# A change to a kernel

A Trainium2 kernel in raw Bass. Each change is traced through the code before it is run; then its result is given, and at the end why.

## The inputs

From the reference program:

~~~python
kernel_name = 'mk_seq_postln_d1_jaxref_r8_549e9b'
_drawn_inputs = setup_inputs
def setup_inputs(seed: int=0):
    np.random.seed(seed)
    _w = jnp.asarray
    def _L0_attn_setup():
        import jax, jax.numpy as jnp
        import numpy as np
        HEAD_NUM = 16
        NEG_BIG = 1000000.0
        key = jax.random.key(seed)
        ks = jax.random.split(key, 5)
        E = 128
        B, S = (1, 512)
        x = jax.random.normal(ks[0], (B, S, E), dtype=jnp.float32)
        W1 = jax.random.normal(ks[1], (E, 3 * E), dtype=jnp.float32) * (1.0 / np.sqrt(E))
        b1 = jax.random.normal(ks[2], (3 * E,), dtype=jnp.float32) * 0.02
        Wp = jax.random.normal(ks[3], (E, E), dtype=jnp.float32) * (1.0 / np.sqrt(E))
        bp = jax.random.normal(ks[4], (E,), dtype=jnp.float32) * 0.02
        return {'x': x, 'W1': W1, 'b1': b1, 'Wp': Wp, 'bp': bp}
    _L0_attn_in = _L0_attn_setup()
    def _L0_ffn_setup():
        import jax, jax.numpy as jnp
        import numpy as np
        DIM = 128
        def _reference_tuple_inner(x, W_r, W_k, W_v, mu_r, mu_k):
            B, T, C = x.shape
            x_prev = jnp.concatenate([jnp.zeros((B, 1, C), x.dtype), x[:, :-1, :]], axis=1)
            xr = mu_r * x + (1.0 - mu_r) * x_prev
            xk = mu_k * x + (1.0 - mu_k) * x_prev
            r = jax.nn.sigmoid(jnp.einsum('btc,dc->btd', xr, W_r))
            k = jnp.einsum('btc,dc->btd', xk, W_k)
            k_act = jnp.square(jax.nn.relu(k))
            out = r * jnp.einsum('btc,dc->btd', k_act, W_v)
            new_state = x[:, -1, :]
            return (out, new_state)
        key = jax.random.key(seed)
        ks = jax.random.split(key, 6)
        B, T, C = (8, 256, DIM)
        x = jax.random.normal(ks[0], (B, T, C), dtype=jnp.float32)
        s = 1.0 / np.sqrt(C)
        W_r = jax.random.uniform(ks[1], (C, C), jnp.float32, -s, s)
        W_k = jax.random.uniform(ks[2], (C, C), jnp.float32, -s, s)
        W_v = jax.random.uniform(ks[3], (C, C), jnp.float32, -s, s)
        mu_r = jax.random.uniform(ks[4], (C,), jnp.float32)
        mu_k = jax.random.uniform(ks[5], (C,), jnp.float32)
        return {'x': x, 'W_r': W_r, 'W_k': W_k, 'W_v': W_v, 'mu_r': mu_r, 'mu_k': mu_k}
    _L0_ffn_in = _L0_ffn_setup()
    _d = {'L0_attn_x': _L0_attn_in['x'], 'L0_attn_W1': _L0_attn_in['W1'], 'L0_attn_b1': _L0_attn_in['b1'], 'L0_attn_Wp': _L0_attn_in['Wp'], 'L0_attn_bp': _L0_attn_in['bp'], 'L0_ffn_W_r': _L0_ffn_in['W_r'], 'L0_ffn_W_k': _L0_ffn_in['W_k'], 'L0_ffn_W_v': _L0_ffn_in['W_v'], 'L0_ffn_mu_r': _L0_ffn_in['mu_r'], 'L0_ffn_mu_k': _L0_ffn_in['mu_k']}
    _x0 = _d['L0_attn_x']
    _d['L0_attn_x'] = jax.random.normal(jax.random.fold_in(jax.random.key(seed), 1), (16, 512, 128), dtype=_x0.dtype)
    del _x0
    return _d
def setup_inputs(seed=0):
    import zlib
    import numpy as np
    out = dict(_drawn_inputs(seed))
    spreads = {}
    factors = {'L0_attn_b1': 3.065, 'L0_attn_bp': 2.784, 'L0_ffn_W_r': 3.182, 'L0_ffn_mu_r': 6.298}
    for name, (base, spread) in spreads.items():
        noise = np.random.default_rng([zlib.crc32(name.encode()), seed]).standard_normal(out[name].shape)
        drawn = base * np.exp(spread * noise) if base else spread * noise
        out[name] = jnp.asarray(drawn.astype(out[name].dtype))
    for name, factor in factors.items():
        out[name] = (out[name] * factor).astype(out[name].dtype)
    return out
~~~

## The kernel

This version passes the check below. Parts that the changes do not touch are left out, as marked.

~~~python
from contextlib import ExitStack
import concourse.bass as bass
from concourse import mybir
F32 = mybir.dt.float32
BF16 = mybir.dt.bfloat16
ACT = mybir.ActivationFunctionType
ALU = mybir.AluOpType
AX_X = mybir.AxisListType.X
P = 128
BATCH, SEQ, E = 16, 512, 128
HEADS, DH = 16, 8
PAIRS = HEADS // 2
BLK = 128
HROWS = 64
QBLK = 64
NQBLK = SEQ // QBLK
TT = SEQ // P
CHUNKS = 5
GROUPS = 2 * CHUNKS
BANKS = 3
QUARTET = 4
TERMS = 6 * DH
MROWS = 2
PARTS = 3
SLOTS = 6
COPIES = ((0, PARTS), (PARTS, 2), (PARTS + 2, 1))
MAXIMA = QUARTET * NQBLK
LOADED = 16 * 2 * 2
EPS = 1e-5
MASKED = -1e30
SCALE = DH ** -0.5
C_IDENT, C_DUP, C_MASK, C_END = 0, 128, 256, 320
OFFSET = {"X": 3, "A": 2, "S": 1, "T": 0, "D": -1, "E": -2, "F": -3}
FIRST_STEP, LAST_STEP = -3, 17
SPARE_USES = {
    ("X", "xT"): (6, 1),
    ("A", "q"): (0, 1), ("A", "k"): (1, 1),
    ("S", "v"): (9, 0), ("S", "max0"): (6, 0),
    ("T", "max1"): (1, 0), ("T", "sums0"): (8, 1),
    ("D", "sums1"): (2, 0), ("D", "attnT"): (3, 0), ("D", "project"): (4, 0), ("D", "hT"): (8, 0),
    ("E", "key"): (2, 1), ("E", "gate"): (5, 0), ("E", "value"): (7, 0),
}
LATE = ("T", "D", "E", "F")
EARLY_OPS = (("k", 0), ("xT", 1))
LEAD = 0
def bank(n):
    return n % BANKS
def bank_free(n):
    return n - BANKS + 1
def active(stage, b):
    return 0 <= b + OFFSET[stage] < BATCH
def before(stage, b):
    return min(max(b + OFFSET[stage], 0), BATCH)
def late(b, g):
    t = GROUPS * b + g + LEAD
    return t // GROUPS, t % GROUPS
FINISHED = {("project", BATCH - 1), ("hT", BATCH - 1), ("key", BATCH - 1), ("gate", BATCH - 1), ("value", BATCH - 1),
            ("gate", BATCH - 2), ("value", BATCH - 2)}
MOVED = {("sums1", BATCH - 1): (1, 1), ("attnT", BATCH - 1): (2, 1), ("key", BATCH - 2): (2, 0)}
# ... lines 60 to 62 left out
    return 1 if (use, n) in EARLY_OPS else 0
def spare_order():
    order = {}
    for b in range(FIRST_STEP, LAST_STEP + 1):
        for g in range(GROUPS):
            for place in range(2):
                due = [(stage, use, frame) for (stage, use), at in SPARE_USES.items()
                       for frame, fg in [late(b, g) if stage in LATE else (b, g)]
                       if MOVED.get((use, before(stage, frame)), at) == (fg, place) and active(stage, frame)]
                assert len(due) <= 1, due
                order[b, g, place] = [(stage, use, before(stage, frame)) for stage, use, frame in due
                                      if (use, before(stage, frame)) not in FINISHED]
    return order
ORDER = spare_order()
def shifted(b, g, by):
    at = GROUPS * b + g + by
    return at // GROUPS, at % GROUPS, 0
def spare_counts():
    counts, used = {}, {}
    for uses in ORDER.values():
        for _, use, n in uses:
            k = spare_bank(use, n)
            counts[use, n] = used.get(k, 0)
            used[k] = counts[use, n] + 1
    return counts
COUNTS = spare_counts()
# ... lines 89 to 95 left out
def max_chunk(c):
    wide = SEQ - QBLK * c
    if c in (0, CHUNKS - 1):
        return [(NQBLK - 1 - c, 0, wide)]
    return [(NQBLK - 1 - c, 0, wide), (c - 1, wide, SEQ - wide)]
def half_of(i, hh):
    return hh ^ (i % 2)
def block_program(nc, x, W1, b1, Wp, bp, Wr, Wk, Wv, mu_r, mu_k, consts, out):
    with ExitStack() as ctx:
        def sb(name, shape, dt=F32):
            return ctx.enter_context(nc.sbuf_tensor(name, shape, dt))
        def ps(name, shape):
            return ctx.enter_context(nc.psum_tensor(name, shape, F32))
        def sem(name):
            return ctx.enter_context(nc.semaphore(name))
        cst = sb("cst", [P, C_END])
        ident = cst[:, C_IDENT:C_IDENT + P]
        dup = sb("dup", [P, P], BF16)
        qmask = sb("qmask", [P, 2, QBLK], BF16)
        w1 = sb("w1", [E, 3 * E])
        w1p = sb("w1p", [E, 3, E])
        wff = sb("wff", [E, 3, E])
        wffT = sb("wffT", [E, 3, E])
        wp = sb("wp", [E, E])
        bp_row = sb("bp_row", [1, E])
        ones = sb("ones", [1, P])
        one_rows = sb("one_rows", [MROWS, SEQ], BF16)
        bias = sb("bias", [P, 2 * E])
        vcol = sb("vcol", [E, 1])
        mus = sb("mus", [P, 2])
        half_power = sb("half_power", [P, TT])
        xa = sb("xa", [P, TT, E])
        xT = sb("xT", [P, BANKS, SEQ])
        qk_rest = sb("qk_rest", [P, 2, SEQ])
        qk_parts = sb("qk_parts", [P, 2 * (SLOTS - 1), SEQ], BF16)
# ... lines 131 to 140 left out
        attnT = sb("attnT", [E, SEQ])
# ... lines 142 to 149 left out
        hT = sb("hT", [P, SEQ + 1])
# ... lines 151 to 154 left out
        ksq = sb("ksq", [P, SEQ])
        gate = sb("gate", [P, SEQ])
# ... lines 157 to 166 left out
        tps = ps("tps", [P, BANKS, SEQ])
        sps = ps("sps", [P, BANKS, SEQ])
        ops = ps("ops", [P, SEQ])
        spare = ps("spare", [P, SEQ])
        d_parts = nc.dram_tensor("d_parts", (2, 2, 2, PAIRS, DH, SLOTS, SEQ), BF16, kind="Internal").ap()
        d_max = nc.dram_tensor("d_max", (2, MROWS, 2, MAXIMA, QBLK), BF16, kind="Internal").ap()
        w1_in = sem("w1_in")
        consts_in = sem("consts_in")
        biases_in = sem("biases_in")
        weights_in = sem("weights_in")
# ... lines 177 to 179 left out
        setup_pe = sem("setup_pe")
        setup_act = sem("setup_act")
        setup_dve = sem("setup_dve")
        armed = sem("armed")
        xa_in = sem("xa_in")
        xres_in = sem("xres_in")
        spare_written = [sem("spare_written"), sem("ops_written"), sem("sps_written")]
        spare_read = [sem("spare_read"), sem("ops_read"), sem("sps_read")]
# ... lines 188 to 222 left out
        finish = {name: sem("finish_" + name) for name in (
            "project", "y", "stats", "moments", "rstd", "h", "hT", "hT_copied", "step", "mix_k", "mix_r", "key", "relu",
            "ksq", "gate", "gate_copied", "value", "gated", "z", "stats2", "moments2", "rstd2", "result")}
        gate_written = sem("gate_written")
        gate_copied = sem("gate_copied")
        value_written = sem("value_written")
        gated_done = sem("gated_done")
        def wait(eng, semaphore, value):
            if value > 0:
                eng.wait_ge(semaphore, value)
        def is_written(eng, use, n, taken=None):
            if 0 <= n < BATCH and spare_bank(use, n) != taken:
                eng.wait_ge(spare_written[spare_bank(use, n)], COUNTS[use, n] + 1)
        def is_read(eng, use, n, taken=None):
            if 0 <= n < BATCH and spare_bank(use, n) != taken:
                eng.wait_ge(spare_read[spare_bank(use, n)], COUNTS[use, n] + 1)
        def part(i, t):
            return qk_parts[:, t if i == 0 else 2 * PARTS - 1 - t, :]
        spares = [spare, ops, sps[:, 0]]
        def run_steps(step):
            for b in range(FIRST_STEP, LAST_STEP + 1):
                step(b)
        block = ctx.enter_context(nc.Block())
        LAST = BATCH - 1
        HALF = SEQ // 2
        first_banks = [spare, sps[:, 1]]
        gate_banks = [tps[:, 0], tps[:, 1]]
        value_banks = [tps[:, 2], sps[:, 2]]
        def tiles_of(half):
            return range(2 * half, 2 * half + 2)
        def load_operand(queue, par, half, qk_i, hh):
            prs = slice(QUARTET * half, QUARTET * half + QUARTET)
            r = HROWS * hh
            queue.dma_start((qop, kop)[qk_i][r:r + TERMS, par, prs, :],
                            d_parts[par, qk_i, hh, prs].rearrange("p d s n -> (d s) p n")).then_inc(ops_in[half], 16)
        def parts_apart(w):
            apart = SLOTS - w
            return qk_parts[:, 0:2 * apart].rearrange("r (k t) n -> r k t n", k=2)[:, :, 0:w]
        @block.sync
        def _(sp):
            sp.dma_start(xa[:], x[0].rearrange("(t p) e -> p t e", p=P)).then_inc(xa_in, 16)
            sp.dma_start(cst[:], consts).then_inc(consts_in, 16)
            sp.dma_start(w1[:], W1).then_inc(w1_in, 16)
            for dst, src in (
                (wp[:], Wp),
                (wff[:, 0, :], Wr), (wff[:, 1, :], Wk), (wff[:, 2, :], Wv),
                (bp_row[:], bp.rearrange("(o n) -> o n", o=1)),
                (mus[:, 0:1], mu_r.rearrange("(n o) -> n o", o=1)),
                (mus[:, 1:2], mu_k.rearrange("(n o) -> n o", o=1)),
            ):
                sp.dma_start(dst, src).then_inc(weights_in, 16)
            def load_max(par, half, count):
                wait(sp, max_split, count + 1)
                sp.dma_start(d_max[half].rearrange("i h r q -> r i h q"),
                             negmax_parts[:].rearrange("r i (h q) -> r i h q", h=2)).then_inc(max_out, 16)
                wait(sp, max_out, 16 * (count + 1))
                for hh in range(2):
                    r = HROWS * hh + TERMS
                    for odd in range(2):
                        sp.dma_start(qop[r:r + MROWS, par, QUARTET * half + odd:QUARTET * half + QUARTET:2, :],
                                     d_max[half, :, half_of(odd, hh)].rearrange(
                                         "i (p o a) q -> o i p (a q)", o=2, a=NQBLK)[odd])\
                            .then_inc(max_in[half], 16)
            def step(b):
# ... lines 287 to 296 left out
                        load_operand(sp, other, 1, 1, hh)
                if active("T", b):
                    load_max(par, 1, 2 * before("T", b) + 1)
                if active("X", b) and before("X", b) > 0:
                    is_written(sp, "xT", before("X", b) - 1)
                    sp.dma_start(xa[:], x[b + OFFSET["X"]].rearrange("(t p) e -> p t e", p=P)).then_inc(xa_in, 16)
                if active("A", b) and before("A", b) == 0:
                    for i in range(2):
                        sp.wait_ge(qk_split, i + 1)
# ... lines 306 to 340 left out
        @block.tensor
        def _(pe):
            def setup_rest():
                pe.wait_ge(weights_in, 16 * 7)
                for i in range(3):
                    last = nc.tensor.transpose(tps[:, 0, E * i:E * i + E], wff[:, i, :], ident)
                last.then_inc(setup_pe, 1)
                pe.wait_ge(biases_in, 16 * 5)
                nc.tensor.matmul(tps[:, 1, 0:E], ones[:], bp_row[:], start=True, stop=False)
                nc.tensor.matmul(tps[:, 1, 0:E], bias[:, 2:3].to_broadcast([E, P]), wp[:], start=False, stop=True)\
                    .then_inc(setup_pe, 1)
            def rowmax_transpose(spare, par, half):
                src = rowmax[:, par, QUARTET * half:QUARTET * half + QUARTET, :].rearrange("p a b -> p (a b)")
                return nc.tensor.transpose(spare[0:MAXIMA, 0:P], src, ident)
            def tokens_by_weights(spare, tokensT, weights):
                for t in range(TT):
                    last = nc.tensor.matmul(spare[:, P * t:P * t + P], tokensT[:, P * t:P * t + P], weights,
                                            start=True, stop=True)
                return last
            def spare_use(use, n):
                k, par = spare_bank(use, n), n % 2
                spare = spares[k]
                wait(pe, spare_read[k], COUNTS[use, n])
                if k == 2:
                    pe.wait_ge(s_reduced, 4 * GROUPS * BATCH)
                if use == "xT":
                    wait(pe, xa_in, 16 * (n + 1))
                    if n == 0:
                        pe.wait_ge(consts_in, 16)
                    for t in range(TT):
                        last = nc.tensor.transpose(spare[:, P * t:P * t + P], xa[:, t, :], ident)
                elif use in ("q", "k"):
                    is_read(pe, "xT", n, k)
                    if n == 0:
                        pe.wait_ge(setup_dve, "qk".index(use) + 1)
                    last = nc.tensor.matmul(spare[:], w1p[:, "qk".index(use), :], xT[:, n % BANKS], start=True, stop=True)
                elif use == "v":
                    is_read(pe, "xT", n, k)
                    if n == 0:
                        pe.wait_ge(setup_dve, 3)
                    last = tokens_by_weights(spare, xT[:, n % BANKS], w1p[:, 2, :])
                elif use == "max0":
                    wait(pe, s_reduced, 4 * GROUPS * n + 2 * GROUPS)
                    last = rowmax_transpose(spare, par, 0)
                elif use == "max1":
                    wait(pe, s_reduced, 4 * GROUPS * (n + 1))
                    last = rowmax_transpose(spare, par, 1)
                elif use in ("sums0", "sums1"):
                    half = int(use[-1])
                    wait(pe, o_copied, 2 * n + half + 1)
                    for t in range(TT):
                        last = nc.tensor.transpose(spare[:, P * t:P * t + P], osum[:, half, P * t:P * t + P], ident)
                elif use == "attnT":
                    is_read(pe, "sums0", n, k)
                    is_read(pe, "sums1", n, k)
                    for t in range(TT):
                        last = nc.tensor.transpose(spare[:, P * t:P * t + P],
                                                   attn[:, t].rearrange("q h d -> q (h d)"), ident)
                elif use == "project":
                    is_read(pe, "attnT", n, k)
                    last = tokens_by_weights(spare, attnT, wp[:])
                elif use == "hT":
                    wait(pe, h_done, n + 1)
                    for t in range(TT):
                        last = nc.tensor.transpose(spare[:, P * t:P * t + P], h[:, par, t, :], ident)
                elif use == "key":
                    wait(pe, mixed_done, 2 * n + 1)
                    last = nc.tensor.matmul(spare[:], wffT[:, 1, :], mixed[:, 1, :], start=True, stop=True)
                elif use == "gate":
                    wait(pe, mixed_done, 2 * n + 2)
                    last = tokens_by_weights(spare, mixed[:, 0, :], wffT[:, 0, :])
                elif use == "value":
                    wait(pe, ksq_done, n + 1)
                    last = tokens_by_weights(spare, ksq, wffT[:, 2, :])
                last.then_inc(spare_written[k], 1)
            def t_chunks(batch, g, i):
                n, par = 4 * GROUPS * batch + 4 * g + i, batch % 2
                half, c = divmod(g, CHUNKS)
                if n == 0:
                    pe.wait_ge(setup_act, 2)
                    pe.wait_ge(kop_ones, 16 * 2)
                if c == 0 and i == 0:
                    wait(pe, max_in[half], 64 * (batch + 1))
                wait(pe, exp_done, bank_free(n + 1))
                chunks = [exp_chunk(c, i), exp_chunk(c, i + 1)]
                for j in range(len(chunks[0])):
                    for k in range(2):
                        t, hh, a, off, w = chunks[k][j]
                        pair = QUARTET * half + t
                        r = slice(HROWS * hh, HROWS * hh + TERMS + MROWS)
                        last = nc.tensor.matmul(tps[:, bank(n + k), off:off + w],
                                                kop[r, par, pair, BLK * a:BLK * a + BLK],
                                                qop[r, par, pair, BLK * a:SEQ], start=True, stop=True)
                        if j == len(chunks[0]) - 1:
                            last.then_inc(t_done, 1)
            def s_masks(batch, g, i):
                n = 4 * GROUPS * batch + 4 * g + i
                half, c = divmod(g, CHUNKS)
                wait(pe, s_reduced, bank_free(n + 1))
                if n == 0:
                    pe.wait_ge(setup_dve, 4)
                blocks = max_chunk(c)
                for k in range(2):
                    r = slice(HROWS * k, HROWS * k + QBLK)
# ... lines 445 to 511 left out
            def by_weights(bank, half, tokensT, weights):
                for i, t in enumerate(tiles_of(half)):
                    last = nc.tensor.matmul(bank[:, P * i:P * i + P], tokensT[:, P * t:P * t + P], weights,
                                            start=True, stop=True)
                return last
            is_read(pe, "attnT", LAST)
            for half in range(2):
                by_weights(first_banks[half], half, attnT, wp[:]).then_inc(finish["project"], 1)
            wait(pe, mixed_done, 2 * LAST)
            tokens_by_weights(sps[:, 2], mixed[:, 0, :], wffT[:, 0, :]).then_inc(gate_written, 1)
            wait(pe, ksq_done, LAST)
            tokens_by_weights(sps[:, 0], ksq, wffT[:, 2, :]).then_inc(value_written, 1)
            for half in range(2):
                pe.wait_ge(finish["h"], half + 1)
                for i, t in enumerate(tiles_of(half)):
                    last = nc.tensor.transpose(first_banks[half][:, P * i:P * i + P], h[:, LAST % 2, t, :], ident)
                last.then_inc(finish["hT"], 1)
            def finish_key(half):
                pe.wait_ge(finish["mix_k"], half + 1)
                nc.tensor.matmul(first_banks[half][:, 0:HALF], wffT[:, 1, :],
                                 mixed[:, 1, HALF * half:HALF * half + HALF], start=True, stop=True)\
                    .then_inc(finish["key"], 1)
            def finish_gate(half):
                pe.wait_ge(finish["mix_r"], half + 1)
                by_weights(gate_banks[half], half, mixed[:, 0, :], wffT[:, 0, :]).then_inc(finish["gate"], 1)
            def finish_value(half):
                pe.wait_ge(finish["ksq"], half + 1)
                if half == 1:
                    pe.wait_ge(gate_copied, 1)
                by_weights(value_banks[half], half, ksq, wffT[:, 2, :]).then_inc(finish["value"], 1)
            finish_key(0)
            finish_gate(0)
            finish_key(1)
            finish_value(0)
            finish_gate(1)
            finish_value(1)
        @block.scalar
        def _(act):
            for i in range(2):
                for hh in range(2):
                    act.dma_start(bias[HROWS * hh:HROWS * hh + HROWS, i:i + 1],
                                  b1.rearrange("(p h i d o) -> h i p d o", h=2, i=3, d=DH, o=1)[hh, i])\
                        .then_inc(biases_in, 16)
            act.dma_start(bias[:, 2:3], b1.rearrange("(a i d o) -> i a d o", i=3, d=DH, o=1)[2]).then_inc(biases_in, 16)
            act.wait_ge(ones_ready, 1)
            for hh in range(2):
                r = HROWS * hh + TERMS
                act.dma_start(kop[r:r + MROWS].rearrange("r a p n -> r (a p) n"),
                              one_rows[:].unsqueeze(1).to_broadcast([MROWS, 2 * PAIRS, SEQ])).then_inc(kop_ones, 16)
            act.wait_ge(biases_in, 16 * 5)
            def setup_rest():
                act.wait_ge(setup_pe, 1)
                nc.scalar.copy(wffT[:, 0:2].rearrange("p a b -> p (a b)"), tps[:, 0, 0:2 * E])
                nc.scalar.activation(wffT[:, 2, :], tps[:, 0, 2 * E:3 * E], ACT.Copy, scale=0.5).then_inc(setup_act, 1)
                act.wait_ge(setup_pe, 2)
                nc.scalar.copy(bias[:, E:2 * E], tps[:, 1, 0:E]).then_inc(setup_act, 1)
            def spare_use(use, n):
                if use in ("sums0", "sums1", "project", "value"):
                    return
                k, par = spare_bank(use, n), n % 2
                spare = spares[k]
                if use in ("max0", "max1"):
                    wait(act, max_split, 2 * n + int(use[-1]))
                is_written(act, use, n)
                if use == "xT":
                    ins = nc.scalar.copy(xT[:, n % BANKS], spare[:])
                elif use == "v":
                    if n == 0:
                        act.wait_ge(vop_cleared, 2)
                    wait(act, pv_done, GROUPS * (n - 1))
                    places = vop[:, par].rearrange("k t p h (c d) -> k (t p) (h c) d", d=DH)
                    ins = nc.scalar.copy(places[:, :, 0:6:5, :],
                                         spare[:].rearrange("k (a h d) -> k a h d", h=2, d=DH))
                elif use == "attnT":
                    ins = nc.scalar.copy(attnT[:], spare[:])
                elif use in ("q", "k"):
                    i = "qk".index(use)
                    if n == 1:
                        act.wait_ge(first_out[1], 48)
                    wait(act, parts_out, 48 * (n - 1))
                    nc.scalar.activation(part(i, 0), spare[:], ACT.Identity, bias=bias[:, i:i + 1])\
                        .then_inc(qk_high, 1)
                    return
                elif use in ("max0", "max1"):
                    ins = nc.scalar.activation(negmax[:], spare[0:MAXIMA, 0:P], ACT.Copy, scale=-1.0)
                elif use == "hT":
                    wait(act, mixed_done, 2 * n)
                    ins = nc.scalar.copy(hT[:, 1:SEQ + 1], spare[:])
                elif use == "key":
                    wait(act, ksq_done, n)
                    ins = nc.scalar.activation(krelu[:], spare[:], ACT.Relu)
                elif use == "gate":
                    is_read(act, "value", n - 1, k)
                    ins = nc.scalar.activation(gate[:], spare[:], ACT.Tanh, scale=0.5)
                ins.then_inc(spare_read[k], 1)
# ... lines 607 to 618 left out
            def split_middle(n, i):
                is_read(act, "qk"[i], n)
                nc.scalar.copy(part(i, 1), qk_rest[:, i, :]).then_inc(qk_middle, 1)
# ... lines 622 to 660 left out
        def _(dve):
            nc.vector.memset(one_rows[:], 1.0).then_inc(ones_ready, 1)
            nc.vector.memset(ones[:], 1.0)
            nc.vector.memset(hT[:, 0:1], 0.0)
            nc.vector.memset(half_power[:], -0.5).then_inc(armed, 1)
            dve.wait_ge(w1_in, 16)
            for i in range(3):
                order = "c (h p d) -> c h p d" if i < 2 else "c (p h d) -> c h p d"
                nc.vector.tensor_copy(
                    w1p[:, i, :].rearrange(order, h=2, d=DH),
                    w1[:].rearrange("c (p h i d) -> c i h p d", h=2, i=3, d=DH)[:, i]).then_inc(setup_dve, 1)
            dve.wait_ge(consts_in, 16)
            nc.vector.tensor_copy(dup[:], cst[:, C_DUP:C_DUP + P])
            for j in range(2):
                last = nc.vector.tensor_copy(qmask[:, j, :], cst[:, C_MASK:C_MASK + QBLK])
            last.then_inc(setup_dve, 1)
            dve.wait_ge(biases_in, 16 * 5)
            def reduce_chunk(batch, g, i):
                n, par = 4 * GROUPS * batch + 4 * g + i, batch % 2
                half, c = divmod(g, CHUNKS)
                wait(dve, s_done, n + 1)
                for a, off, w in max_chunk(c):
                    last = nc.vector.reduce_max(rowmax[:, par, QUARTET * half + i, a:a + 1],
                                                sps[:, bank(n), off:off + w], axis=AX_X)
                last.then_inc(s_reduced, 1)
# ... lines 686 to 693 left out
            def spare_use(use, n):
                if use not in ("q", "k", "sums0", "sums1", "project", "value"):
                    return
                k = spare_bank(use, n)
                spare = spares[k]
                if use in ("q", "k"):
                    i = "qk".index(use)
                    wait(dve, qk_high, 2 * n + i + 1)
                    wait(dve, qk_split, 2 * (n - 1) + i + 1)
                    last = nc.vector.scalar_tensor_tensor(qk_rest[:, i, :], spare[:], bias[:, i:i + 1], part(i, 0),
                                                          ALU.add, ALU.subtract)
                elif use in ("sums0", "sums1"):
                    half = int(use[-1])
                    is_written(dve, use, n)
                    is_written(dve, "attnT", n - 1, k)
                    tiles = spare[:].rearrange("q (t r s h d) -> q s t r h d", t=TT, r=QUARTET, s=2, h=2)
                    nc.vector.reciprocal(inv[:, half], tiles[:, 1, :, :, :, 0]).then_inc(inv_done, 1)
                    wait(dve, inv_done, 2 * n + half + 1)
                    for t in range(TT):
                        last = nc.vector.tensor_tensor(
                            attn[:, t, DH * half:DH * half + DH].rearrange("q (r h) d -> q r h d", h=2),
                            tiles[:, 0, t], inv[:, half, t].unsqueeze(3).to_broadcast([P, QUARTET, 2, DH]), ALU.mult)
                elif use == "project":
                    wait(dve, xbias_done, n + 1)
                    is_written(dve, use, n)
                    last = nc.vector.tensor_tensor(y[:].rearrange("p t e -> p (t e)"), spare[:],
                                                   xbias[:].rearrange("p t e -> p (t e)"), ALU.add)
                elif use == "value":
                    wait(dve, z_done, n)
                    is_read(dve, "gate", n, k)
                    is_written(dve, use, n)
                    last = nc.vector.scalar_tensor_tensor(gated[:], gate[:], 1.0, spare[:], ALU.add, ALU.mult)
                last.then_inc(spare_read[k], 1)
# ... lines 727 to 831 left out
        def _(pool):
# ... lines 833 to 839 left out
            def mask_group(batch, g):
                wait(pool, exp_done, 4 * GROUPS * batch + 4 * g + 4)
                for _, _, _, off, _ in exp_chunk(g % CHUNKS, 0):
                    v = probs[:, g % 2, :, off:off + BLK]
                    last = nc.gpsimd.affine_select(out=v, in_=v, compare_op=ALU.is_ge, fill=0.0, base=0,
                                                   pattern=[[0, QUARTET], [1, BLK]], channel_multiplier=-1)
                last.then_inc(masked, 1)
            def split_low(n, i):
                wait(pool, qk_middle, 2 * n + i + 1)
                nc.gpsimd.tensor_tensor(part(i, 2), qk_rest[:, i, :], part(i, 1), ALU.subtract).then_inc(qk_split, 1)
            def split_max(n, half):
                m = 2 * n + half
                is_read(pool, ("max0", "max1")[half], n)
                wait(pool, max_out, 16 * m)
                nc.gpsimd.tensor_scalar(negmax_parts[:, 0, :], negmax[:], 1.0, 0.0, ALU.mult, ALU.add).then_inc(max_high, 1)
                wait(pool, max_high, m + 1)
                nc.gpsimd.tensor_tensor(negmax_parts[:, 1, :], negmax[:], negmax_parts[:, 0, :], ALU.subtract)\
                    .then_inc(max_split, 1)
            def inverse_deviation(i, n, done_moments, done_eps, done_rstd):
                wait(pool, done_moments, n + 1)
                nc.gpsimd.tensor_scalar(vareps[:, i, :], moments[:, i, :, 1], EPS, None, ALU.add).then_inc(done_eps, 1)
                wait(pool, done_eps, n + 1)
                nc.gpsimd.tensor_tensor(rstd[:, i, :], vareps[:, i, :], half_power[:], ALU.pow).then_inc(done_rstd, 1)
            def mix_step(n):
                is_read(pool, "hT", n)
                nc.gpsimd.tensor_tensor(step_d[:], hT[:, 1:SEQ + 1], hT[:, 0:SEQ], ALU.subtract)\
                    .then_inc(step_done, 1)
            def mix_sum(n, i):
                wait(pool, step_done if i == 1 else mixed_done, n + 1 if i == 1 else 2 * n + 1)
                nc.gpsimd.tensor_scalar(scaled[:], step_d[:], mus[:, i:i + 1], None, ALU.mult).then_inc(scaled_done, 1)
                wait(pool, scaled_done, 2 * n + 2 - i)
                nc.gpsimd.tensor_tensor(mixed[:, i, :], scaled[:], hT[:, 0:SEQ], ALU.add).then_inc(mixed_done, 1)
            def step(b):
                for g in range(GROUPS):
# ... lines 874 to 876 left out
                    if tg == 1 and active("F", tb) and before("F", tb) < LAST - 1:
                        inverse_deviation(1, before("F", tb), moments2_done, vareps2_done, rstd2_done)
                    for half, use in enumerate(("max0", "max1")):
                        for _, due, n in ORDER.get(shifted(b, g, -1), []):
                            if due == use:
                                split_max(n, half)
                    if g in (2, 3) and active("A", b):
                        split_low(before("A", b), g - 2)
                    if tg == 2 and active("D", tb):
                        n = before("D", tb)
                        if n == 0:
                            pool.wait_ge(setup_act, 2)
                        wait(pool, xres_in, 16 * (n + 1))
                        is_read(pool, "project", n - 1)
                        nc.gpsimd.tensor_tensor(xbias[:], xres[:],
                                                bias[:, E:2 * E].unsqueeze(1).to_broadcast([P, TT, E]),
                                                ALU.add).then_inc(xbias_done, 1)
                    if tg == 4 and active("E", tb) and before("E", tb) < LAST:
                        n = before("E", tb)
                        is_read(pool, "key", n)
                        nc.gpsimd.tensor_tensor(ksq[:], krelu[:], krelu[:], ALU.mult).then_inc(ksq_done, 1)
                    if tg == 5 and active("D", tb) and before("D", tb) < LAST:
                        inverse_deviation(0, before("D", tb), moments_done, vareps_done, rstd_done)
# ... lines 900 to 902 left out
                        wait(pool, result_done, n)
                        nc.gpsimd.tensor_tensor(z[:].rearrange("p t e -> p (t e)"), gated[:],
                                                h[:, n % 2].rearrange("p t e -> p (t e)"), ALU.add).then_inc(z_done, 1)
                    if tg == 9 and active("D", tb) and before("D", tb) < LAST:
                        mix_step(before("D", tb))
                        mix_sum(before("D", tb), 1)
                    if active("T", tb):
                        mask_group(before("T", tb), tg)
# ... lines 911 to 927 left out
def shape_constants(np):
    c = np.zeros((P, C_END), np.float32)
    c[:, C_IDENT:C_IDENT + P] = np.eye(P)
    c[:, C_DUP:C_DUP + P] = np.tile(np.eye(QBLK), (2, 2))
    c[:, C_MASK:C_MASK + QBLK] = np.tile(np.triu(np.full((QBLK, QBLK), MASKED), 1), (2, 1))
    return c
INPUTS = ["L0_attn_x", "L0_attn_W1", "L0_attn_b1", "L0_attn_Wp", "L0_attn_bp",
          "L0_ffn_W_r", "L0_ffn_W_k", "L0_ffn_W_v", "L0_ffn_mu_r", "L0_ffn_mu_k"]
def kernel(**inputs):
    import numpy as np
    import concourse.bacc as bacc
    from concourse.bass_utils import run_bass_kernel_spmd
    nc = bacc.Bacc("TRN2", target_bir_lowering=False, num_devices=1)
    arrays = {name: np.ascontiguousarray(inputs[name]) for name in INPUTS}
    arrays["shape_constants"] = shape_constants(np)
    args = [nc.dram_tensor(name, a.shape, mybir.dt.from_np(a.dtype), kind="ExternalInput").ap()
            for name, a in arrays.items()]
    args.append(nc.dram_tensor("out", (BATCH, SEQ, E), F32, kind="ExternalOutput").ap())
    block_program(nc, *args)
    return run_bass_kernel_spmd(nc, [arrays], core_ids=[0]).results[0]["out"]
~~~

## The check

Each version is built for the chip and then run in the instruction-level simulator with its race detector on. The run must end, and the outputs must be finite and agree with the reference within bounds. A version can fail by a data race, a semaphore race, a deadlock, NaN or inf, wrong values, a read of memory that it has not written, or a refusal by the build. The simulator fills memory that was never written with NaN and refuses most reads of bytes that still belong to an earlier tile.

## Change 1, to the kernel above

~~~diff
--- before.py
+++ after.py
@@ -25,23 +25,23 @@
 SLOTS = 6
 COPIES = ((0, PARTS), (PARTS, 2), (PARTS + 2, 1))
 MAXIMA = QUARTET * NQBLK
+COLUMNS = 5
 LOADED = 16 * 2 * 2
 EPS = 1e-5
 MASKED = -1e30
 SCALE = DH ** -0.5
 C_IDENT, C_DUP, C_MASK, C_END = 0, 128, 256, 320
 OFFSET = {"X": 3, "A": 2, "S": 1, "T": 0, "D": -1, "E": -2, "F": -3}
-FIRST_STEP, LAST_STEP = -3, 17
+FIRST_STEP, LAST_STEP = -2, 17
 SPARE_USES = {
-    ("X", "xT"): (6, 1),
     ("A", "q"): (0, 1), ("A", "k"): (1, 1),
-    ("S", "v"): (9, 0), ("S", "max0"): (6, 0),
+    ("S", "v"): (9, 1), ("S", "max0"): (5, 1),
     ("T", "max1"): (1, 0), ("T", "sums0"): (8, 1),
-    ("D", "sums1"): (2, 0), ("D", "attnT"): (3, 0), ("D", "project"): (4, 0), ("D", "hT"): (8, 0),
-    ("E", "key"): (2, 1), ("E", "gate"): (5, 0), ("E", "value"): (7, 0),
+    ("D", "sums1"): (2, 0), ("D", "attnT"): (3, 0), ("D", "project"): (4, 0), ("D", "hT"): (7, 1),
+    ("E", "key"): (3, 1), ("E", "gate"): (5, 0), ("E", "value"): (6, 1),
 }
 LATE = ("T", "D", "E", "F")
-EARLY_OPS = (("k", 0), ("xT", 1))
+EARLY_OPS = (("k", 0),)
 LEAD = 0
 def bank(n):
     return n % BANKS
@@ -100,7 +100,7 @@
     return [(NQBLK - 1 - c, 0, wide), (c - 1, wide, SEQ - wide)]
 def half_of(i, hh):
     return hh ^ (i % 2)
-def block_program(nc, x, W1, b1, Wp, bp, Wr, Wk, Wv, mu_r, mu_k, consts, out):
+def block_program(nc, x, xT_in, W1, columns, Wp, bp, Wff, consts, out):
     with ExitStack() as ctx:
         def sb(name, shape, dt=F32):
             return ctx.enter_context(nc.sbuf_tensor(name, shape, dt))
@@ -112,19 +112,17 @@
         ident = cst[:, C_IDENT:C_IDENT + P]
         dup = sb("dup", [P, P], BF16)
         qmask = sb("qmask", [P, 2, QBLK], BF16)
-        w1 = sb("w1", [E, 3 * E])
         w1p = sb("w1p", [E, 3, E])
-        wff = sb("wff", [E, 3, E])
         wffT = sb("wffT", [E, 3, E])
+        value_weights = sb("value_weights", [E, E])
         wp = sb("wp", [E, E])
         bp_row = sb("bp_row", [1, E])
         ones = sb("ones", [1, P])
         one_rows = sb("one_rows", [MROWS, SEQ], BF16)
-        bias = sb("bias", [P, 2 * E])
-        vcol = sb("vcol", [E, 1])
-        mus = sb("mus", [P, 2])
+        scalars = sb("scalars", [P, COLUMNS])
+        mus = scalars[:, 3:5]
+        bias_row = sb("bias_row", [P, E])
         half_power = sb("half_power", [P, TT])
-        xa = sb("xa", [P, TT, E])
         xT = sb("xT", [P, BANKS, SEQ])
         qk_rest = sb("qk_rest", [P, 2, SEQ])
         qk_parts = sb("qk_parts", [P, 2 * (SLOTS - 1), SEQ], BF16)
@@ -181,7 +179,7 @@
         setup_act = sem("setup_act")
         setup_dve = sem("setup_dve")
         armed = sem("armed")
-        xa_in = sem("xa_in")
+        xT_loaded = [sem("xT_loaded0"), sem("xT_loaded1"), sem("xT_loaded2")]
         xres_in = sem("xres_in")
         spare_written = [sem("spare_written"), sem("ops_written"), sem("sps_written")]
         spare_read = [sem("spare_read"), sem("ops_read"), sem("sps_read")]
@@ -260,17 +258,11 @@
             return qk_parts[:, 0:2 * apart].rearrange("r (k t) n -> r k t n", k=2)[:, :, 0:w]
         @block.sync
         def _(sp):
-            sp.dma_start(xa[:], x[0].rearrange("(t p) e -> p t e", p=P)).then_inc(xa_in, 16)
+            sp.dma_start(xT[:, 0], xT_in[0]).then_inc(xT_loaded[0], 16)
             sp.dma_start(cst[:], consts).then_inc(consts_in, 16)
-            sp.dma_start(w1[:], W1).then_inc(w1_in, 16)
-            for dst, src in (
-                (wp[:], Wp),
-                (wff[:, 0, :], Wr), (wff[:, 1, :], Wk), (wff[:, 2, :], Wv),
-                (bp_row[:], bp.rearrange("(o n) -> o n", o=1)),
-                (mus[:, 0:1], mu_r.rearrange("(n o) -> n o", o=1)),
-                (mus[:, 1:2], mu_k.rearrange("(n o) -> n o", o=1)),
-            ):
-                sp.dma_start(dst, src).then_inc(weights_in, 16)
+            sp.dma_start(wp[:], Wp).then_inc(weights_in, 16)
+            sp.dma_start(bp_row[:], bp.rearrange("(o n) -> o n", o=1)).then_inc(weights_in, 16)
+            sp.dma_start(wffT[:], Wff).then_inc(weights_in, 16)
             def load_max(par, half, count):
                 wait(sp, max_split, count + 1)
                 sp.dma_start(d_max[half].rearrange("i h r q -> r i h q"),
@@ -297,9 +289,10 @@
                         load_operand(sp, other, 1, 1, hh)
                 if active("T", b):
                     load_max(par, 1, 2 * before("T", b) + 1)
-                if active("X", b) and before("X", b) > 0:
-                    is_written(sp, "xT", before("X", b) - 1)
-                    sp.dma_start(xa[:], x[b + OFFSET["X"]].rearrange("(t p) e -> p t e", p=P)).then_inc(xa_in, 16)
+                if active("X", b):
+                    n = before("X", b)
+                    is_written(sp, "v", n - BANKS)
+                    sp.dma_start(xT[:, n % BANKS], xT_in[b + OFFSET["X"]]).then_inc(xT_loaded[n % BANKS], 16)
                 if active("A", b) and before("A", b) == 0:
                     for i in range(2):
                         sp.wait_ge(qk_split, i + 1)
@@ -341,13 +334,11 @@
         @block.tensor
         def _(pe):
             def setup_rest():
-                pe.wait_ge(weights_in, 16 * 7)
-                for i in range(3):
-                    last = nc.tensor.transpose(tps[:, 0, E * i:E * i + E], wff[:, i, :], ident)
-                last.then_inc(setup_pe, 1)
-                pe.wait_ge(biases_in, 16 * 5)
+                pe.wait_ge(weights_in, 16 * 3)
+                pe.wait_ge(setup_dve, 1)
+                pe.wait_ge(biases_in, 16)
                 nc.tensor.matmul(tps[:, 1, 0:E], ones[:], bp_row[:], start=True, stop=False)
-                nc.tensor.matmul(tps[:, 1, 0:E], bias[:, 2:3].to_broadcast([E, P]), wp[:], start=False, stop=True)\
+                nc.tensor.matmul(tps[:, 1, 0:E], scalars[:, 2:3].to_broadcast([E, P]), wp[:], start=False, stop=True)\
                     .then_inc(setup_pe, 1)
             def rowmax_transpose(spare, par, half):
                 src = rowmax[:, par, QUARTET * half:QUARTET * half + QUARTET, :].rearrange("p a b -> p (a b)")
@@ -363,21 +354,12 @@
                 wait(pe, spare_read[k], COUNTS[use, n])
                 if k == 2:
                     pe.wait_ge(s_reduced, 4 * GROUPS * BATCH)
-                if use == "xT":
-                    wait(pe, xa_in, 16 * (n + 1))
+                if use in ("q", "k"):
+                    wait(pe, xT_loaded[n % BANKS], 16 * (n // BANKS + 1))
                     if n == 0:
-                        pe.wait_ge(consts_in, 16)
-                    for t in range(TT):
-                        last = nc.tensor.transpose(spare[:, P * t:P * t + P], xa[:, t, :], ident)
-                elif use in ("q", "k"):
-                    is_read(pe, "xT", n, k)
-                    if n == 0:
-                        pe.wait_ge(setup_dve, "qk".index(use) + 1)
+                        pe.wait_ge(w1_in, 16)
                     last = nc.tensor.matmul(spare[:], w1p[:, "qk".index(use), :], xT[:, n % BANKS], start=True, stop=True)
                 elif use == "v":
-                    is_read(pe, "xT", n, k)
-                    if n == 0:
-                        pe.wait_ge(setup_dve, 3)
                     last = tokens_by_weights(spare, xT[:, n % BANKS], w1p[:, 2, :])
                 elif use == "max0":
                     wait(pe, s_reduced, 4 * GROUPS * n + 2 * GROUPS)
@@ -387,6 +369,8 @@
                     last = rowmax_transpose(spare, par, 1)
                 elif use in ("sums0", "sums1"):
                     half = int(use[-1])
+                    if n == half == 0:
+                        pe.wait_ge(consts_in, 16)
                     wait(pe, o_copied, 2 * n + half + 1)
                     for t in range(TT):
                         last = nc.tensor.transpose(spare[:, P * t:P * t + P], osum[:, half, P * t:P * t + P], ident)
@@ -411,7 +395,7 @@
                     last = tokens_by_weights(spare, mixed[:, 0, :], wffT[:, 0, :])
                 elif use == "value":
                     wait(pe, ksq_done, n + 1)
-                    last = tokens_by_weights(spare, ksq, wffT[:, 2, :])
+                    last = tokens_by_weights(spare, ksq, value_weights[:])
                 last.then_inc(spare_written[k], 1)
             def t_chunks(batch, g, i):
                 n, par = 4 * GROUPS * batch + 4 * g + i, batch % 2
@@ -438,7 +422,7 @@
                 half, c = divmod(g, CHUNKS)
                 wait(pe, s_reduced, bank_free(n + 1))
                 if n == 0:
-                    pe.wait_ge(setup_dve, 4)
+                    pe.wait_ge(setup_dve, 1)
                 blocks = max_chunk(c)
                 for k in range(2):
                     r = slice(HROWS * k, HROWS * k + QBLK)
@@ -520,7 +504,7 @@
             wait(pe, mixed_done, 2 * LAST)
             tokens_by_weights(sps[:, 2], mixed[:, 0, :], wffT[:, 0, :]).then_inc(gate_written, 1)
             wait(pe, ksq_done, LAST)
-            tokens_by_weights(sps[:, 0], ksq, wffT[:, 2, :]).then_inc(value_written, 1)
+            tokens_by_weights(sps[:, 0], ksq, value_weights[:]).then_inc(value_written, 1)
             for half in range(2):
                 pe.wait_ge(finish["h"], half + 1)
                 for i, t in enumerate(tiles_of(half)):
@@ -538,7 +522,7 @@
                 pe.wait_ge(finish["ksq"], half + 1)
                 if half == 1:
                     pe.wait_ge(gate_copied, 1)
-                by_weights(value_banks[half], half, ksq, wffT[:, 2, :]).then_inc(finish["value"], 1)
+                by_weights(value_banks[half], half, ksq, value_weights[:]).then_inc(finish["value"], 1)
             finish_key(0)
             finish_gate(0)
             finish_key(1)
@@ -547,24 +531,19 @@
             finish_value(1)
         @block.scalar
         def _(act):
-            for i in range(2):
-                for hh in range(2):
-                    act.dma_start(bias[HROWS * hh:HROWS * hh + HROWS, i:i + 1],
-                                  b1.rearrange("(p h i d o) -> h i p d o", h=2, i=3, d=DH, o=1)[hh, i])\
-                        .then_inc(biases_in, 16)
-            act.dma_start(bias[:, 2:3], b1.rearrange("(a i d o) -> i a d o", i=3, d=DH, o=1)[2]).then_inc(biases_in, 16)
+            act.dma_start(w1p[:], W1).then_inc(w1_in, 16)
+            act.dma_start(scalars[:], columns).then_inc(biases_in, 16)
             act.wait_ge(ones_ready, 1)
             for hh in range(2):
                 r = HROWS * hh + TERMS
                 act.dma_start(kop[r:r + MROWS].rearrange("r a p n -> r (a p) n"),
                               one_rows[:].unsqueeze(1).to_broadcast([MROWS, 2 * PAIRS, SEQ])).then_inc(kop_ones, 16)
-            act.wait_ge(biases_in, 16 * 5)
+            act.wait_ge(biases_in, 16)
             def setup_rest():
+                act.wait_ge(weights_in, 16 * 3)
+                nc.scalar.activation(value_weights[:], wffT[:, 2, :], ACT.Copy, scale=0.5).then_inc(setup_act, 1)
                 act.wait_ge(setup_pe, 1)
-                nc.scalar.copy(wffT[:, 0:2].rearrange("p a b -> p (a b)"), tps[:, 0, 0:2 * E])
-                nc.scalar.activation(wffT[:, 2, :], tps[:, 0, 2 * E:3 * E], ACT.Copy, scale=0.5).then_inc(setup_act, 1)
-                act.wait_ge(setup_pe, 2)
-                nc.scalar.copy(bias[:, E:2 * E], tps[:, 1, 0:E]).then_inc(setup_act, 1)
+                nc.scalar.copy(bias_row[:], tps[:, 1, 0:E]).then_inc(setup_act, 1)
             def spare_use(use, n):
                 if use in ("sums0", "sums1", "project", "value"):
                     return
@@ -573,9 +552,7 @@
                 if use in ("max0", "max1"):
                     wait(act, max_split, 2 * n + int(use[-1]))
                 is_written(act, use, n)
-                if use == "xT":
-                    ins = nc.scalar.copy(xT[:, n % BANKS], spare[:])
-                elif use == "v":
+                if use == "v":
                     if n == 0:
                         act.wait_ge(vop_cleared, 2)
                     wait(act, pv_done, GROUPS * (n - 1))
@@ -589,7 +566,7 @@
                     if n == 1:
                         act.wait_ge(first_out[1], 48)
                     wait(act, parts_out, 48 * (n - 1))
-                    nc.scalar.activation(part(i, 0), spare[:], ACT.Identity, bias=bias[:, i:i + 1])\
+                    nc.scalar.activation(part(i, 0), spare[:], ACT.Identity, bias=scalars[:, i:i + 1])\
                         .then_inc(qk_high, 1)
                     return
                 elif use in ("max0", "max1"):
@@ -663,18 +640,12 @@
             nc.vector.memset(ones[:], 1.0)
             nc.vector.memset(hT[:, 0:1], 0.0)
             nc.vector.memset(half_power[:], -0.5).then_inc(armed, 1)
-            dve.wait_ge(w1_in, 16)
-            for i in range(3):
-                order = "c (h p d) -> c h p d" if i < 2 else "c (p h d) -> c h p d"
-                nc.vector.tensor_copy(
-                    w1p[:, i, :].rearrange(order, h=2, d=DH),
-                    w1[:].rearrange("c (p h i d) -> c i h p d", h=2, i=3, d=DH)[:, i]).then_inc(setup_dve, 1)
             dve.wait_ge(consts_in, 16)
             nc.vector.tensor_copy(dup[:], cst[:, C_DUP:C_DUP + P])
             for j in range(2):
                 last = nc.vector.tensor_copy(qmask[:, j, :], cst[:, C_MASK:C_MASK + QBLK])
             last.then_inc(setup_dve, 1)
-            dve.wait_ge(biases_in, 16 * 5)
+            dve.wait_ge(biases_in, 16)
             def reduce_chunk(batch, g, i):
                 n, par = 4 * GROUPS * batch + 4 * g + i, batch % 2
                 half, c = divmod(g, CHUNKS)
@@ -700,7 +671,7 @@
                     i = "qk".index(use)
                     wait(dve, qk_high, 2 * n + i + 1)
                     wait(dve, qk_split, 2 * (n - 1) + i + 1)
-                    last = nc.vector.scalar_tensor_tensor(qk_rest[:, i, :], spare[:], bias[:, i:i + 1], part(i, 0),
+                    last = nc.vector.scalar_tensor_tensor(qk_rest[:, i, :], spare[:], scalars[:, i:i + 1], part(i, 0),
                                                           ALU.add, ALU.subtract)
                 elif use in ("sums0", "sums1"):
                     half = int(use[-1])
@@ -889,7 +860,7 @@
                         wait(pool, xres_in, 16 * (n + 1))
                         is_read(pool, "project", n - 1)
                         nc.gpsimd.tensor_tensor(xbias[:], xres[:],
-                                                bias[:, E:2 * E].unsqueeze(1).to_broadcast([P, TT, E]),
+                                                bias_row[:].unsqueeze(1).to_broadcast([P, TT, E]),
                                                 ALU.add).then_inc(xbias_done, 1)
                     if tg == 4 and active("E", tb) and before("E", tb) < LAST:
                         n = before("E", tb)
@@ -903,8 +874,9 @@
                         wait(pool, result_done, n)
                         nc.gpsimd.tensor_tensor(z[:].rearrange("p t e -> p (t e)"), gated[:],
                                                 h[:, n % 2].rearrange("p t e -> p (t e)"), ALU.add).then_inc(z_done, 1)
+                    if tg == 8 and active("D", tb) and before("D", tb) < LAST:
+                        mix_step(before("D", tb))
                     if tg == 9 and active("D", tb) and before("D", tb) < LAST:
-                        mix_step(before("D", tb))
                         mix_sum(before("D", tb), 1)
                     if active("T", tb):
                         mask_group(before("T", tb), tg)
@@ -933,13 +905,29 @@
     return c
 INPUTS = ["L0_attn_x", "L0_attn_W1", "L0_attn_b1", "L0_attn_Wp", "L0_attn_bp",
           "L0_ffn_W_r", "L0_ffn_W_k", "L0_ffn_W_v", "L0_ffn_mu_r", "L0_ffn_mu_k"]
+def by_use(np, a):
+    parts = a.reshape(a.shape[:-1] + (PAIRS, 2, 3, DH))
+    return [np.swapaxes(parts[..., 0, :], -3, -2).reshape(a.shape[:-1] + (E,)),
+            np.swapaxes(parts[..., 1, :], -3, -2).reshape(a.shape[:-1] + (E,)),
+            parts[..., 2, :].reshape(a.shape[:-1] + (E,))]
+def laid_out(np, x, W1, b1, Wp, bp, Wr, Wk, Wv, mu_r, mu_k):
+    return {
+        "x": x,
+        "x_by_channel": np.swapaxes(x, 1, 2),
+        "W1": np.stack(by_use(np, W1), axis=1),
+        "columns": np.stack(by_use(np, b1) + [mu_r, mu_k], axis=1),
+        "Wp": Wp,
+        "bp": bp,
+        "Wff": np.stack([Wr.T, Wk.T, Wv.T], axis=1),
+        "shape_constants": shape_constants(np),
+    }
 def kernel(**inputs):
     import numpy as np
     import concourse.bacc as bacc
     from concourse.bass_utils import run_bass_kernel_spmd
     nc = bacc.Bacc("TRN2", target_bir_lowering=False, num_devices=1)
-    arrays = {name: np.ascontiguousarray(inputs[name]) for name in INPUTS}
-    arrays["shape_constants"] = shape_constants(np)
+    arrays = {name: np.ascontiguousarray(a) for name, a in
+              laid_out(np, *[np.asarray(inputs[name]) for name in INPUTS]).items()}
     args = [nc.dram_tensor(name, a.shape, mybir.dt.from_np(a.dtype), kind="ExternalInput").ap()
             for name, a in arrays.items()]
     args.append(nc.dram_tensor("out", (BATCH, SEQ, E), F32, kind="ExternalOutput").ap())
~~~

### Trace

1. The diff, hunk by hunk.
 - Constants: `COLUMNS = 5`, `FIRST_STEP` -3 to -2, `xT` dropped from `SPARE_USES` and `EARLY_OPS`. `v` moves to (9, 1), `max0` from (6, 0) to (5, 1), `hT` to (7, 1), `key` to (3, 1), `value` to (6, 1).
 - Buffers: `w1`, `wff`, `bias`, `vcol`, `mus`, `xa` go; `value_weights`, `scalars`, `bias_row` come. `xa_in` becomes `xT_loaded[0..2]`.
 - Sync: `xT` is loaded by DMA from `xT_in`; `weights_in` totals 48.
 - Tensor: setup transposes go; `q`/`k` wait on `xT_loaded` and `w1_in`; value matmuls read `value_weights`.
 - Scalar: loads `w1p` and `scalars`; makes `value_weights` and `bias_row`.
 - Vector: the three `w1p` copies and their three `setup_dve` increments go.
 - Pool: `bias_row` in `xbias`; `mix_step` moves to tg 8.
 - Host: `by_use`, `laid_out`.

2. Host layout. `W1` reshapes to (128, 8, 2, 3, 8); part 0 is (128, 8, 2, 8), swapped to (128, 2, 8, 8) and flattened to (128, 128), the old `h p d` order. Part 2 keeps `(p h d)`. Stacking on axis 1 gives (128, 3, 128), the shape of `w1p`. `columns` is (128, 5): q, k, v, mu_r, mu_k, and `mus = scalars[:, 3:5]` picks the last two. `Wff` is (128, 3, 128). The dictionary order matches `x, xT_in, W1, columns, Wp, bp, Wff, consts`, then `out`. This closes.

3. Does the slot table still satisfy `assert len(due) <= 1`? The base places are (0,1) q, (1,1) k, (9,1) v, (5,1) max0, (1,0) max1, (8,1) sums0, (2,0) sums1, (3,0) attnT, (4,0) project, (7,1) hT, (3,1) key, (5,0) gate, (6,1) value: all distinct. The `MOVED` ones fall at b = 16: sums1 15 at (1,1), where `A` is inactive because 16 + 2 = 18; attnT 15 at (2,1), now empty; key 14 at (2,0), vacated by sums1. The assertion holds and the tables build.

4. Are the `xT` loads ordered? Item 0 loads before the loop. At b = -2, n = 1 and `is_written(sp, "v", -2)` emits nothing; b = -1 gives n = 2. At b = 0, n = 3 goes to slot 0 after `v` of item 0 is written, and `q` and `k` of item 0 precede `v` on the tensor queue, where the Trainium skill's TensorE page has matmuls complete in program order. At b = 12, n = 15 waits for `v` 12. `q` of n = 3 waits `xT_loaded[0] >= 32`, and the second increment can only follow `v` 0, after the wait for 16 was met. One semaphore per slot leaves no mixing of increments. Closed.

5. Setup counts. `weights_in` gets three DMAs, waited at 48. `biases_in` gets one, waited at 16 by scalar, vector and tensor. `setup_dve` now has one printed increment, and both printed waits ask for 1. `setup_pe` has one increment and a wait for 1. `setup_act` has two increments, matching `wait_ge(setup_act, 2)`. `value_weights` is written from the loaded `wffT[:, 2, :]` before the first of those increments. `n == half == 0` puts `consts_in` before the first `ident` use in sums0, but `max0` of item 0 uses `ident` earlier; there the tensor queue depends on `s_reduced`, which needs `s_masks` and its `setup_dve >= 1`, itself after `consts_in`. Closed.

6. `mix_step` at tg 8. `hT` is issued at (7, 1), and `mix_step` waits `is_read(pool, "hT", n)`. `mix_sum(n, 1)` at tg 9 still waits `step_done >= n + 1`. The place of `mix_sum(n, 0)` is left out, so the reuse of `step_d` rests on an unseen line; nothing printed opposes it.

7. Who follows the move of `max0`? Pool finds its work by looking it up:
 `for _, due, n in ORDER.get(shifted(b, g, -1), []):` with `if due == use: split_max(n, half)`.
 `shifted` ends in `return at // GROUPS, at % GROUPS, 0`, so the key always has place 0. Before, `max0` at (6, 0) was found at g = 7, since `shifted(b, 7, -1)` is (b, 6, 0). Does the new place get found? At g = 6 the key is (b, 5, 0), and that entry holds only `gate` (when active). `max0` lies under (b, 5, 1), a key this lookup never forms. `max1` at (1, 0) is found at g = 2.

8. Check by trips. Item 0: S is active at b = -1, so `max0` 0 is at (-1, 5, 1); pool at g = 6 of b = -1 reads (-1, 5, 0), which is empty because `E` is inactive. Middle, item 8 at b = 7: key (7, 5, 0) yields `gate` 5. Last, item 15 at b = 14: `gate` 12. In no trip is `split_max(n, 0)` called. Could a left-out part of pool's `step` call it? Those lines are unchanged, and in the passing version the printed loop already issued every `split_max(n, 0)`; a second call would increment `max_high` and `max_split` a third time per item. The diff touches neither `shifted` nor the loop.

9. Consequence. `max_split` is incremented only in `split_max`. The tensor engine transposes `max0` 0 and scalar writes `negmax`, but pool never splits it. `load_max` opens with `wait(sp, max_split, count + 1)`: item 0, half 0 needs at least 1, so no `max_in[0]` increment comes. `t_chunks(0, 0, 0)` waits `max_in[0] >= 64` and never starts.

10. Could `max1` of item 0 break the stall? Scalar's own copy of it waits `max_split >= 2 * 0 + 1 = 1`. The only remaining incrementer is pool's `split_max(0, 1)` at b = 0, g = 2, which waits `is_read` of `max1` 0, made by that very scalar copy. Moreover pool reaches g = 2 only after `mask_group(0, 0)`, which waits `exp_done >= 4`; the exponentials need `t_chunks`. Sync, tensor, scalar and pool thus wait in a ring, independent of timing.

11. Weighing. The loads, setup counts and layouts close on printed lines. The unsplit `max0` stops the kernel on every schedule, at the first item's scores. No race was found among the accesses that run before it. The forecast is a hang, with `max_split` stuck at 0.

Verdict before the run: it deadlocks (chance of passing: 3 in 100).

### Result

The version deadlocked.

~~~text
DeadlockException: Deadlock detected!
simulate(): machine quiescent with 48 timeline(s) still parked — deadlock:
  core 0 I-12014: parked on SemWait { wait: SyncWait { sync_type: semaphore, id: 137, ant_name: Some("exp_done"), wait_mode: sem_ge_imm, wait_value: Some(4), wait_reg: None }, receive_overhead_ns: 35 }
  core 0 I-7344: parked on SemWait { wait: SyncWait { sync_type: semaphore, id: 136, ant_name: Some("t_done"), wait_mode: sem_ge_imm, wait_value: Some(1), wait_reg: None }, receive_overhead_ns: 8 }
  core 0 I-88: parked on SemWait { wait: SyncWait { sync_type: semaphore, id: 132, ant_name: Some("max_split"), wait_mode: sem_ge_imm, wait_value: Some(1), wait_reg: None }, receive_overhead_ns: 0 }
  core 0 I-909: parked on SemWait { wait: SyncWait { sync_type: semaphore, id: 134, ant_name: Some("max_in0"), wait_mode: sem_ge_imm, wait_value: Some(64), wait_reg: None }, receive_overhead_ns: 29 }
[cut]
~~~

## Trying a fix

Steps 7 to 10 found it: `max0` sits under (b, 5, 1), but pool's key ends in place 0. I-88 is parked on `max_split` at 1, I-909 on `max_in0` at 64, I-7344 on `t_done` at 1, I-12014 on `exp_done` at 4. The message is cut after these. The repair must let pool's lookup cover both places.

~~~diff
--- before.py
+++ after.py
@@ -849,7 +849,8 @@
                         inverse_deviation(1, before("F", tb), moments2_done, vareps2_done, rstd2_done)
                     for half, use in enumerate(("max0", "max1")):
-                        for _, due, n in ORDER.get(shifted(b, g, -1), []):
-                            if due == use:
-                                split_max(n, half)
+                        for place in range(2):
+                            for _, due, n in ORDER.get(shifted(b, g, -1)[:2] + (place,), []):
+                                if due == use:
+                                    split_max(n, half)
                     if g in (2, 3) and active("A", b):
                         split_low(before("A", b), g - 2)
~~~

Each `max0` is now found once, at g = 6, and each `max1` still at g = 2, so `max_split` rises twice per item in order. Pool waits at g = 6 for a scalar copy placed at (5, 1), as it already does for `key` from (3, 1) at tg 4. The risk is in unprinted scheduling lines that may also assume a place, and in faults that the early stall hid, such as the moved `hT` and `mix_step`. Chance of passing: 77 in 100.

The patched version passed the check.

The run confirms that a lookup over both places clears the stall and that the unprinted scheduling lines accept the split at g = 6; no chip ran the patched version. It cures the fault, adds no wait beyond those inside the restored `split_max` calls, and keeps `max0` at (5, 1) with the rest of the change. The moved `hT` and `mix_step` passed only together with the other hunks, so neither is proven alone. The printed lines show no other place to mend.

## Why change 1 failed

The deciding rule comes from the code: a wait whose increment is never issued cannot end. `ORDER` is keyed by step, group and place, and a key that names the wrong place draws no error. In the first kernel `max0` stood at place 0, which protected the same lookup. A chip would hang too, since the half 0 increments of `max_split` are absent from the program and the first half 1 increment stands behind the ring of step 10; this was not run there.

The trace in hindsight. The forecast was right. Step 7 decided it, by setting the fixed 0 in `shifted` against the new (5, 1). Recounted: `gate` 5 at b = 7 and `gate` 12 at b = 14 in step 8, 64 in step 9, and 4 and 1 in step 10 agree with the code. Step 6 left the place of `mix_sum(n, 0)` open; step 8 inferred that left-out Pool lines make no call, and step 9 took the half 0 `load_max` call from left-out lines. The deadlock message bears out the last two. The patched version keeps step 6's `mix_step` place, and the check raised nothing there.

To carry over. When a schedule entry moves to another step, group or place, check every consumer that rebuilds its key, and run the lookup for the first item to see whether its semaphore increments are still issued.
